# Start-up of the graph kernel: order of the first loads, and how node group 0's three edge chunks are split between gather, vector, scalar and tensor engines

A Trainium2 kernel in raw Bass, reviewed for correctness before it was run.

## The reference

~~~python
import numpy as np
import jax
import jax.numpy as jnp
def _softmax(x, axis=-1):
    return jax.nn.softmax(x, axis=axis)
def _gelu(x):
    return jax.nn.gelu(x, approximate=True)
def _silu(x):
    return jax.nn.silu(x)
def _sigmoid(x):
    return jax.nn.sigmoid(x)
def _layernorm(x, axis=-1, eps=1e-05):
    m = jnp.mean(x, axis=axis, keepdims=True)
    v = jnp.var(x, axis=axis, keepdims=True)
    return (x - m) / jnp.sqrt(v + eps)
def _scatter_add(tgt, idx, src, axis=0):
    return tgt.at[idx].add(src)
def _segment_sum(src, seg, n):
    return jax.ops.segment_sum(src, seg, n)
kernel_name = 'mk_gnn_resnorm_d1_gnn_r32_854637'
def setup_inputs(seed: int=0):
    np.random.seed(seed)
    _w = jnp.asarray
    def _rec_inputs():
        import jax
        import jax.numpy as jnp
        _gk = jax.random.key(seed)
        x = -0.000202 + 1 * jax.random.normal(jax.random.fold_in(_gk, 1), (50000, 128), jnp.float32)
        src = jax.random.randint(jax.random.fold_in(_gk, 2), (25000,), 0, 50000, jnp.int32)
        dst = jax.random.randint(jax.random.fold_in(_gk, 3), (25000,), 0, 50000, jnp.int32)
        _o = jnp.argsort(dst, stable=True)
        src = src[_o]
        dst = dst[_o]
        edge_attr_128 = -5.16925e-05 + 1.00005 * jax.random.normal(jax.random.fold_in(_gk, 11), (25000, 128), jnp.float32)
        return (x, src, dst, edge_attr_128)
    x, src, dst, edge_attr_128 = _rec_inputs()
    def _L0_gnn_setup():
        import jax, jax.numpy as jnp
        import numpy as np
        N_NODES = 50000
        N_EDGES = 25000
        D = 128
        key = jax.random.key(seed)
        ks = jax.random.split(key, 6)
        node_feat = jax.random.normal(ks[0], (N_NODES, D), dtype=jnp.float32)
        edge_index = jax.random.randint(ks[1], (2, N_EDGES), 0, N_NODES, dtype=jnp.int64)
        edge_attr = jax.random.normal(ks[2], (N_EDGES, D), dtype=jnp.float32)
        W1 = jax.random.normal(ks[3], (D, 2 * D), dtype=jnp.float32) * (1.0 / np.sqrt(D))
        b1 = jnp.zeros((2 * D,), dtype=jnp.float32)
        W2 = jax.random.normal(ks[4], (2 * D, D), dtype=jnp.float32) * (1.0 / np.sqrt(2 * D))
        b2 = jnp.zeros((D,), dtype=jnp.float32)
        return {'node_feat': node_feat, 'edge_index': edge_index, 'edge_attr': edge_attr, 'W1': W1, 'b1': b1, 'W2': W2, 'b2': b2}
    _L0_gnn_all = _L0_gnn_setup()
    _L0_gnn_in = {k: v for k, v in _L0_gnn_all.items() if k in ('W1', 'b1', 'W2', 'b2')}
    del _L0_gnn_all
    return {'x': x, 'src': src, 'dst': dst, 'edge_attr_128': edge_attr_128, 'L0_gnn_W1': _L0_gnn_in['W1'], 'L0_gnn_b1': _L0_gnn_in['b1'], 'L0_gnn_W2': _L0_gnn_in['W2'], 'L0_gnn_b2': _L0_gnn_in['b2']}
def reference(x, src, dst, edge_attr_128, L0_gnn_W1, L0_gnn_b1, L0_gnn_W2, L0_gnn_b2):
    import jax
    import jax.numpy as jnp
    def _L0_gnn_ref(node_feat, edge_index, edge_attr, W1, b1, W2, b2):
        import jax, jax.numpy as jnp
        import numpy as np
        N_NODES = 50000
        N_EDGES = 25000
        D = 128
        src = edge_index[0]
        dst = edge_index[1]
        msg = jax.nn.relu(node_feat[src] + edge_attr)
        agg = jax.ops.segment_sum(msg, dst, num_segments=node_feat.shape[0])
        h = node_feat + agg
        h = jax.nn.relu(h @ W1 + b1) @ W2 + b2
        return jax.nn.relu(h)
    edge_index = jnp.stack([src, dst])
    x = _layernorm(x + _L0_gnn_ref(x, edge_index, edge_attr_128, L0_gnn_W1, L0_gnn_b1, L0_gnn_W2, L0_gnn_b2), axis=-1)
    return x
_drawn_inputs = setup_inputs
def setup_inputs(seed=0):
    import zlib
    import numpy as np
    out = dict(_drawn_inputs(seed))
    spreads = {'L0_gnn_b1': (0.0, 0.1), 'L0_gnn_b2': (0.0, 0.1)}
    factors = {}
    for name, (base, spread) in spreads.items():
        noise = np.random.default_rng([zlib.crc32(name.encode()), seed]).standard_normal(out[name].shape)
        drawn = base * np.exp(spread * noise) if base else spread * noise
        out[name] = jnp.asarray(drawn.astype(out[name].dtype))
    for name, factor in factors.items():
        out[name] = (out[name] * factor).astype(out[name].dtype)
    return out
~~~

## The kernel before

This version passed the check below.

Parts that the change does not touch are left out, as marked.

~~~python
import concourse.bass as bass
from concourse import mybir
from contextlib import ExitStack
FP32 = mybir.dt.float32
FP32R = mybir.dt.float32r
INT32 = mybir.dt.int32
ALU = mybir.AluOpType
ACT = mybir.ActivationFunctionType
AX_X = mybir.AxisListType.X
LN_EPS = 1e-5
T = 4
G = 128 * T
P0 = [0, 44, 86, 128]
K = len(P0) - 1
WP = max(P0[k + 1] - P0[k] for k in range(K))
EW = 128
ORDER = [1, 2, 0]
LT = 3
LP0 = [0, 56, 112]
LK = len(LP0) - 1
LP = LP0[-1]
LW = max(LP0[k + 1] - LP0[k] for k in range(LK))
ROWS = 125
CHECKED = 30
FAR = float(1 << 20)
EB, XB, ZB, YB, SB = 6, 6, 6, 4, 4
X_FIRST, X_AHEAD = 2, 5
GATHER_AHEAD = 3
ACT_TILES = 1
EA_FIRST, EA_AHEAD = 2, 5
FIRST_CHUNKS = 5
SECOND = {1: (0, P0[1]), 2: (0, 128), 3: (0, 128), 4: (P0[2], 128)}
NEXT = (3, 4)
PARTS = {0: [slice(0, 2), slice(2, 3)], 1: [slice(0, len(NEXT))], 2: [slice(1, 3), slice(0, 1)], 3: [slice(0, 2), slice(2, 3)]}
WHOLE = {2: 0, 3: 1}
def partitions(g, c):
    return LP if g == c["LAST"] else 128
def tiles(g, c):
    return LT if g == c["LAST"] else T
def windows(g, c):
    return LK if g == c["LAST"] else K
def parts(g, c):
    return PARTS.get(g, [slice(0, windows(g, c))])
def parts_to(g, c):
    return sum(len(parts(i, c)) for i in range(g))
def halves_to(g, c):
    return sum(len(parts(i, c)) - (i in WHOLE) for i in range(g))
def loads_to(slot, g, first, c):
    return 16 * sum(len(NEXT) if i == 1 else windows(i, c) for i in range(slot, g + 1, EB) if i >= first)
def rows(dram, g, c):
    t = tiles(g, c)
    return dram[g * G:g * G + partitions(g, c) * t, :].rearrange("(p t) d -> p t d", t=t)
def window_starts(nc, g, c):
    _, starts = nc.values_load_multi_w_load_instructions(
        c["starts_row"][0:1, bass.ds(g, 1), 0:K].rearrange("a g k -> a (g k)"), engines=(mybir.EngineType.SP,),
        min_val=0, max_val=c["LAST_WINDOW"],
        skip_runtime_bounds_check_because="prepare clamps every start to the last window, and sums of row and count are not negative")
    return starts
def start_x(sp, x, g, slot, c):
    sp.dma_start(c["x_sb"][0:partitions(g, c), slot, 0:tiles(g, c), :], rows(x, g, c)).then_inc(c["x_loaded"][slot], 16)
def start_edge_attr(sp, edge_attr, starts, slot, ks, c):
    for k in ks:
        sp.dma_start(c["pre_msg"][:, slot, k, :], edge_attr[bass.ds(starts[k], EW), :]).then_inc(c["ea_loaded"][slot], 16)
def start_gather(nc, x, g, k, loaded, c):
    nc.gpsimd.indirect_dma_start(
        out=c["x_src"][:, g % EB, k, :], out_offset=None, in_=x,
        in_offset=bass.IndirectOffsetOnAxis(ap=c["src_of"][:, g, k:k + 1], axis=0)).then_inc(loaded, 16)
def start_window(nc, pairs, k, c):
    nc.gpsimd.indirect_dma_start(
        out=c["window"][:, k, :, :].rearrange("g e a -> g (e a)"), out_offset=None, in_=pairs,
        in_offset=bass.IndirectOffsetOnAxis(ap=c["window_start_i"][:, k:k + 1], axis=0)).then_inc(c["window_loaded"][k], 16)
def start_first_gather(nc, x, k, c):
    loaded = c["first_loaded"][2 if k in NEXT else 0 if k < 2 else 1]
    g, place = (1, k - NEXT[0]) if k in NEXT else (0, k)
    nc.gpsimd.indirect_dma_start(
        out=c["x_src"][:, g, place, :], out_offset=None, in_=x,
        in_offset=bass.IndirectOffsetOnAxis(ap=c["first_pairs"][:, k, 0:1], axis=0)).then_inc(loaded, 16)
def first_nodes(tile, k):
    return tile.rearrange("p (t q) -> p t q", t=T)[:, :, P0[k]:]
def select_first(nc, k, c):
    return nc.vector.tensor_scalar(first_nodes(c["first_sel"][:, k, :], k), first_nodes(c["node_in_group"], k),
                                   c["first_dst"][:, k:k + 1], None, ALU.is_equal).then_inc(c["first_sel_ready"], 1)
def second_nodes(tile, k):
    return tile.rearrange("p (t q) -> p t q", t=T)[:, :, SECOND[k][0]:SECOND[k][1]]
def select_second(nc, k, c):
    return nc.vector.tensor_scalar(second_nodes(c["second_sel"][:, k - 1, :], k), second_nodes(c["node_in_group"], k),
                                   c["first_dst"][:, k:k + 1], -float(G), ALU.subtract, ALU.is_equal).then_inc(c["first_sel_ready"], 1)
def target_nodes(nc, dve, k, ps, c):
    dve.wait_ge(c["dst_T_ready"], ORDER.index(k) + 1)
    return nc.vector.tensor_tensor(c["dst_of"][:, :, k], ps, c["node_row"][:, k, :], ALU.subtract)
def turn_window(nc, pe, k, src_ps, dst_ps, c):
    GROUPS = c["GROUPS"]
    pe.wait_ge(c["window_loaded"][k], 16)
    nc.tensor.transpose(src_ps, c["window"][:, k, :, 0], c["ident"][0:GROUPS, 0:GROUPS]).then_inc(c["src_T_ready"], 1)
    nc.tensor.transpose(dst_ps, c["window"][:, k, :, 1], c["ident"][0:GROUPS, 0:GROUPS]).then_inc(c["dst_T_ready"], 1)
def prepare(nc, x, edge_attr, dst, pairs, w1, b1, w2, b2, c, sb, sem):
    edges, = dst.shape
    ROW = edges // ROWS
    GROUPS, LAST_WINDOW, HC = c["GROUPS"], c["LAST_WINDOW"], c["HC"]
    FIRST_OF_LAST = c["LAST"] * G
    last_first = [FIRST_OF_LAST + LT * LP0[min(k, LK)] for k in range(K + 1)]
    assert ROWS * ROW == edges and max(ROWS, GROUPS) <= 128
    ident, eps_col, b2_sb, node_in_range = c["ident"], c["eps_col"], c["b2_sb"], c["node_in_range"]
    range_node = c["range_node"]
    prep_ps = c["prep_ps"]
# ... lines 106 to 118 left out
    dst_next = sb("dst_next", [ROWS, 1], INT32)
    first_pairs, first_dst = c["first_pairs"], c["first_dst"]
    dst_rows_f = sb("dst_rows_f", [ROWS, ROW + 1])
    unsorted = sb("unsorted", [ROWS, ROW - 1])
# ... lines 123 to 134 left out
    next_cleared = sem("next_cleared")
    first_loaded = sem("first_loaded")
    next_loaded = sem("next_loaded")
    pairs_loaded = sem("pairs_loaded")
    more_pairs_loaded = sem("more_pairs_loaded")
    first_dst_ready = c["first_dst_ready"]
    weights_loaded = c["weights_loaded"]
    pool_consts = c["pool_consts"]
    ident_ready = sem("ident_ready")
    vec = sem("vec")
    eps_ready = sem("eps_ready")
    dst_f_ready = sem("dst_f_ready")
    row_of_ready = sem("row_of_ready")
    row_holds_ready = sem("row_holds_ready")
    row_found = sem("row_found")
    start_ready = c["start_ready"]
    starts_ready = sem("starts_ready")
    starts_summed = c["starts_summed"]
    flags_ready = c["flags_ready"]
    flags_summed = sem("flags_summed")
    def prepare_sync(sp):
        sp.dma_start(dst_rows[:, :], dst.rearrange("(r e) -> r e", e=ROW)).then_inc(dst_loaded, 16)
        sp.wait_ge(next_cleared, 1)
        sp.dma_start(dst_next[0:ROWS - 1, :], bass.AP(dst.tensor, ROW, [[ROW, ROWS - 1], [1, 1]]),
                     allow_slow_non_contiguous=True).then_inc(next_loaded, 16)
        sp.dma_start(first_pairs[:, 1:FIRST_CHUNKS, :], pairs[EW:FIRST_CHUNKS * EW, :].rearrange("(k p) a -> p k a", p=EW),
                     allow_slow_non_contiguous=True).then_inc(more_pairs_loaded, 16)
        start_x(sp, x, 0, 0, c)
        for k in range(K):
            sp.dma_start(c["pre_msg"][:, 0, k, :], edge_attr[k * EW:(k + 1) * EW, :]).then_inc(c["ea_loaded"][0], 16)
        sp.dma_start(c["w1_sb"][:, :], w1).then_inc(weights_loaded, 16)
        sp.dma_start(c["w2_sb"][:, :, :], w2.rearrange("(c p) n -> p c n", p=128)).then_inc(weights_loaded, 16)
        for h in range(HC):
            sp.dma_start(c["b1_sb"][:, h:h + 1], b1[h * 128:(h + 1) * 128].rearrange("(p a) -> p a", a=1)).then_inc(weights_loaded, 16)
        sp.dma_start(b2_sb[:, 0, :], b2.rearrange("(a n) -> a n", a=1).to_broadcast([128, b2.shape[0]])).then_inc(weights_loaded, 16)
        start_x(sp, x, 1, 1, c)
        for k in NEXT:
            sp.dma_start(c["pre_msg"][:, 1, k - NEXT[0], :], edge_attr[k * EW:(k + 1) * EW, :]).then_inc(c["ea_loaded"][1], 16)
    def prepare_gpsimd(pool):
        nc.gpsimd.iota(row_of[:, :], pattern=[[0, 1]], base=0, channel_multiplier=1,
                       allow_small_or_imprecise_dtypes=True).then_inc(pool_consts, 1)
        nc.gpsimd.iota(node_row[:, :, :], pattern=[[0, K + 1], [G, GROUPS]], base=0, channel_multiplier=0,
                       allow_small_or_imprecise_dtypes=True).then_inc(pool_consts, 1)
        nc.gpsimd.iota(range_node[:, :], pattern=[[0, K + 1]], base=0, channel_multiplier=G,
                       allow_small_or_imprecise_dtypes=True).then_inc(pool_consts, 1)
        nc.gpsimd.memset(ident[:, :], 0.0).then_inc(pool_consts, 1)
        pool.wait_ge(pool_consts, 4)
        nc.gpsimd.affine_select(out=ident[:, :], in_=ident[:, :], compare_op=ALU.not_equal, fill=1.0,
                                base=0, pattern=[[-1, 128]], channel_multiplier=1).then_inc(ident_ready, 1)
        nc.gpsimd.iota(node_in_range[:, 0, :].rearrange("p (t q) -> p t q", t=T), pattern=[[1, T], [T, WP]], base=0,
                       channel_multiplier=0, allow_small_or_imprecise_dtypes=True).then_inc(pool_consts, 1)
        nc.gpsimd.iota(c["node_in_last"][:, 0, :].rearrange("p (t q) -> p t q", t=LT), pattern=[[1, LT], [LT, LW]], base=0,
                       channel_multiplier=0, allow_small_or_imprecise_dtypes=True).then_inc(pool_consts, 1)
        nc.gpsimd.iota(c["node_in_group"][:, :].rearrange("p (t q) -> p t q", t=T), pattern=[[1, T], [T, 128]], base=0,
                       channel_multiplier=0, allow_small_or_imprecise_dtypes=True).then_inc(pool_consts, 1)
        pool.wait_ge(pairs_loaded, 16)
        start_first_gather(nc, x, 0, c)
        pool.wait_ge(more_pairs_loaded, 16)
        start_first_gather(nc, x, 1, c)
        start_first_gather(nc, x, 2, c)
        start_first_gather(nc, x, NEXT[0], c)
        pool.wait_ge(start_ready, 1)
        start_window(nc, pairs, ORDER[0], c)
        start_first_gather(nc, x, NEXT[1], c)
        pool.wait_ge(start_ready, 2)
        start_window(nc, pairs, ORDER[1], c)
    chain = [0]
    def link(dve, ins):
# ... lines 203 to 214 left out
    def check_ends(dve):
        count_before(dve, K, K)
        link(dve, first_edge(K))
        nc.vector.scalar_tensor_tensor(violations[0:GROUPS, 0:K], edge_start[:, 1:K + 1], -float(EW), window_start[:, :],
                                       ALU.add, ALU.is_gt)
        nc.vector.tensor_tensor(violations[0:GROUPS, K + 2:K + 4], edge_start[:, 0:2], second_bounds[:, 0:2], ALU.is_lt)
# ... lines 221 to 231 left out
    def prepare_vector(dve):
# ... lines 233 to 238 left out
        link(dve, nc.vector.memset(second_bounds[:, 2:4], FAR))
        for i, bound in enumerate((EW, 2 * EW, NEXT[1] * EW, (NEXT[1] + 1) * EW)):
            last = nc.vector.memset(second_bounds[0:2, i:i + 1], float(bound))
        link(dve, last)
# ... lines 243 to 255 left out
        link(dve, last)
        dve.wait_ge(first_loaded, 16)
        link(dve, nc.vector.tensor_tensor(first_of[:, :], dst_first[:, :], lowest[:, :], ALU.min))
        link(dve, nc.vector.tensor_scalar(row_before[:, 1, :], node_row[0:ROWS, 1, :], first_of[:, 0:1], None, ALU.is_gt))
        dve.wait_ge(next_loaded, 16)
        link(dve, nc.vector.tensor_tensor(next_of[:, :], dst_next[:, :], highest[:, :], ALU.max))
        def mark_rows(k):
            nc.vector.scalar_tensor_tensor(row_holds[:, k, :], node_row[0:ROWS, k, :], next_of[:, 0:1], row_before[:, k, :],
                                           ALU.is_le, ALU.mult).then_inc(row_holds_ready, 1)
        mark_rows(1)
        nc.vector.tensor_scalar(row_before[:, 2:K + 1, :], node_row[0:ROWS, 2:K + 1, :], first_of[:, 0:1], None, ALU.is_gt)
        link(dve, nc.vector.tensor_scalar(row_before[:, 0, :], node_row[0:ROWS, 0, :], first_of[:, 0:1], None, ALU.is_gt))
        for k in ORDER[1:] + [K]:
            mark_rows(k)
        dve.wait_ge(dst_f_ready, 1)
        link(dve, nc.vector.tensor_tensor(unsorted[:, :], dst_rows_f[:, 1:ROW], dst_rows_f[:, 2:ROW + 1], ALU.is_gt))
        for i, k in enumerate(ORDER):
            count_before(dve, k, i)
            nc.vector.scalar_tensor_tensor(window_start_i[:, k:k + 1], found_ps[k][:, 0:1], in_row[:, k:k + 1],
                                           last_window[:, :], ALU.add, ALU.min).then_inc(start_ready, 1)
        for k in ORDER:
            last = first_edge(k)
        link(dve, last)
        nc.vector.tensor_scalar(window_start[:, :], edge_start[:, 0:K], float(LAST_WINDOW), None, ALU.min).then_inc(starts_ready, 1)
    def prepare_scalar(act):
        act.dma_start(dst_first[:, :], bass.AP(dst.tensor, 0, [[ROW, ROWS], [1, 1]]),
                      allow_slow_non_contiguous=True).then_inc(first_loaded, 16)
        act.dma_start(first_pairs[:, 0, :], pairs[0:EW, :]).then_inc(pairs_loaded, 16)
        act.wait_ge(eps_ready, 1)
        nc.scalar.activation(table_mark[:, :], eps_col[:, :], ACT.Sqrt)
        act.wait_ge(dst_loaded, 16)
        nc.scalar.activation(dst_rows_f[:, 1:ROW + 1], dst_rows[:, :], ACT.Copy).then_inc(dst_f_ready, 1)
        act.wait_ge(pairs_loaded, 16)
        act.wait_ge(more_pairs_loaded, 16)
        nc.scalar.activation(first_dst[:, :], first_pairs[:, :, 1], ACT.Copy).then_inc(first_dst_ready, 1)
    def prepare_tensor(pe):
        pe.wait_ge(dst_f_ready, 1)
        pe.wait_ge(row_of_ready, 1)
        for i, k in enumerate(ORDER):
            pe.wait_ge(row_holds_ready, i + 1)
            nc.tensor.matmul(found_ps[k], row_holds[:, k, :], dst_rows_f[:, 0:ROW + 1], start=True, stop=True).then_inc(row_found, 1)
        pe.wait_ge(ident_ready, 1)
        pe.wait_ge(c["x_loaded"][0], 16)
        for t in range(T):
            nc.tensor.matmul(c["hT_ps"][:, t, :], c["x_sb"][:, 0, t, :], ident[:, :], is_transpose=True,
                             start=(t == 0), stop=False, skip_group_check=True)
        pe.wait_ge(starts_ready, 1)
        for k in range(K):
            last = nc.tensor.matmul(starts_ps[:, k * GROUPS:(k + 1) * GROUPS], window_start[:, k:k + 1],
# ... lines 305 to 310 left out
def main_path(nc, x, pairs, edge_attr, out, c, sb, sem, checks):
    D = x.shape[1]
    GROUPS, LAST, HC = c["GROUPS"], c["LAST"], c["HC"]
    ident, eps_col, b2_sb, node_in_range = c["ident"], c["eps_col"], c["b2_sb"], c["node_in_range"]
    w1_sb, b1_sb, w2_sb = c["w1_sb"], c["b1_sb"], c["w2_sb"]
    src_of, dst_of = c["src_of"], c["dst_of"]
    hT_ps, h1T_ps, h2_ps = c["hT_ps"], c["h1T_ps"], c["h2_ps"]
# ... lines 318 to 320 left out
    def sum_bank(g):
        return bank_of[g].rearrange("p (t n) -> p t n", t=T) if g in bank_of else hT_ps
    x_sb, pre_msg, x_loaded, ea_loaded = c["x_sb"], c["pre_msg"], c["x_loaded"], c["ea_loaded"]
    x_src, sel = c["x_src"], c["sel"]
    msg_hi = sb("msg_hi", [128, EB, K, D], FP32R)
    msg_lo = sb("msg_lo", [128, EB, K, D], FP32R)
    msg_whole = sb("msg_whole", [128, len(WHOLE), D])
    hT = sb("hT", [128, T, 128])
    h1T = sb("h1T", [128, HC, T, 128])
# ... lines 330 to 341 left out
    msg_hi_ready = sem("msg_hi_ready")
    msg_lo_ready = sem("msg_lo_ready")
    hT_summed = sem("hT_summed")
    hT_copied = sem("hT_copied")
# ... lines 346 to 362 left out
    def main_sync(sp):
# ... lines 364 to 367 left out
        def load_ea(g):
            starts = window_starts(nc, g, c)
            if g >= EB:
                sp.wait_ge(msg_lo_ready, parts_to(g - EB + 1, c))
            start_edge_attr(sp, edge_attr, starts, g % EB, range(windows(g, c)), c)
        def store(g):
            if g < LAST - 2:
                sp.wait_ge(y_ready, g + 1)
            else:
                sp.wait_ge(y_pool_ready, g - (LAST - 2) + 1)
            if g == LAST - 1:
                sp.wait_ge(last_y_act_ready, 1)
            sp.dma_start(rows(out, g, c), y[:, g % YB, :, :]).then_inc(out_stored[g % YB], 16)
        sp.wait_ge(c["weights_loaded"], 16 * (3 + HC))
        sp.wait_ge(c["starts_row_ready"], 1)
        for g in range(EA_FIRST, EA_AHEAD):
# ... lines 384 to 399 left out
    def main_gpsimd(pool):
        pool.wait_ge(c["start_ready"], K)
        start_window(nc, pairs, 0, c)
        for g in (2, 3):
            for i, ks in enumerate(parts(g, c)):
                for k in range(ks.start, ks.stop):
                    if g == 2:
                        pool.wait_ge(c["src_of_ready"], ORDER.index(k) + 1)
                    start_gather(nc, x, g, k, c["first_loaded"][2 * g + i], c)
        for g in range(4, GROUPS):
            back = g - GATHER_AHEAD
# ... lines 411 to 425 left out
    def main_vector(dve):
        def select(g):
            in_range, width = (c["node_in_last"], LT * LW) if g == LAST else (node_in_range, T * WP)
            n = windows(g, c)
            nc.vector.tensor_tensor(sel[:, g % EB, 0:n, 0:width], in_range[:, :, :].to_broadcast([128, n, width]),
                                    dst_of[:, g:g + 1, 0:n].rearrange("p a k -> p k a").to_broadcast([128, n, width]),
                                    ALU.is_equal).then_inc(sel_ready, 1)
        def edge_attr_there(g):
            dve.wait_ge(ea_loaded[g % EB], loads_to(g % EB, g, 0, c))
        def add_edge_attr(g, i=0):
# ... lines 436 to 438 left out
            if g < 4:
                dve.wait_ge(c["first_loaded"][2 * g + i], 16 * (ks.stop - ks.start))
            else:
                dve.wait_ge(xsrc_loaded[g % EB], loads_to(g % EB, g, 4, c))
            nc.vector.tensor_tensor(pre_msg[:, g % EB, ks, :], pre_msg[:, g % EB, ks, :], x_src[:, g % EB, ks, :],
                                    ALU.add).then_inc(sum_ready, 1)
        def low_part(g, i=0):
            ks = parts(g, c)[i]
            dve.wait_ge(msg_hi_ready, halves_to(g, c) + i + 1)
            nc.vector.scalar_tensor_tensor(msg_lo[:, g % EB, ks, :], pre_msg[:, g % EB, ks, :], 0.0,
                                           msg_hi[:, g % EB, ks, :].bitcast(FP32), ALU.max, ALU.subtract).then_inc(msg_lo_ready, 1)
        def whole_part(g):
            ks = parts(g, c)[1]
            dve.wait_ge(sum_ready, parts_to(g, c) + 2)
            nc.vector.tensor_scalar(msg_whole[:, WHOLE[g], :], pre_msg[:, g % EB, ks.start, :], 0.0, None,
                                    ALU.max).then_inc(msg_lo_ready, 1)
        def add_bias(g):
            p, n = partitions(g, c), tiles(g, c)
            dve.wait_ge(h2_summed, g + 1)
            nc.vector.tensor_tensor(h2[0:p, g % 2, 0:n, :], h2_ps[g % 2][0:p, 0:n, :], b2_sb[0:p, :, :].to_broadcast([p, n, D]),
                                    ALU.add).then_inc(h2_ready, 1)
        def z_free(g):
# ... lines 461 to 475 left out
            dve.wait_ge(stats_ready, g + 1)
            for t in range(tiles(g, c)):
                if t == 1 and g >= 1 and inside(g + 3):
                    edge_attr_there(g + 3)
                last = nc.vector.bn_aggr(mean_var[0:p, g % SB, t, :], stats[0:p, g % SB, t, :])
            last.then_inc(var_ready, 1)
        def reciprocal(g):
            p, n = partitions(g, c), tiles(g, c)
            dve.wait_ge(std_ready, g + 1)
            nc.vector.reciprocal(rstd[0:p, g % SB, 0:n], std[0:p, g % SB, 0:n]).then_inc(rstd_ready, 1)
        def shifts(g):
            p, n = partitions(g, c), tiles(g, c)
            dve.wait_ge(rstd_ready, g + 1)
            nc.vector.scalar_tensor_tensor(shift[0:p, g % SB, 0:n], mean_var[0:p, g % SB, 0:n, 0], -1.0, rstd[0:p, g % SB, 0:n],
                                           ALU.mult, ALU.mult).then_inc(shift_ready, 1)
        dve.wait_ge(c["pool_consts"], 7)
        dve.wait_ge(c["first_dst_ready"], 1)
        select_first(nc, 2, c)
        select_first(nc, 0, c)
        select_first(nc, 1, c)
        add_edge_attr(0, 0)
        add_edge_attr(0, 1)
        low_part(0, 0)
        low_part(0, 1)
        select_second(nc, 1, c)
        select_second(nc, 2, c)
        target_nodes(nc, dve, ORDER[0], dst_ps[ORDER[0]], c).then_inc(targets_ready, 1)
        select_second(nc, 3, c)
        select_second(nc, 4, c)
        add_edge_attr(1)
        low_part(1)
        checks["check_order"](dve)
        checks["check_ends"](dve)
        for k in ORDER[1:]:
            target_nodes(nc, dve, k, dst_ps[k], c).then_inc(targets_ready, 1)
        dve.wait_ge(targets_ready, K)
        select(2)
        add_bias(0)
        add_edge_attr(2, 0)
        add_x(0)
        low_part(2, 0)
        add_edge_attr(2, 1)
        whole_part(2)
        select(3)
# ... lines 520 to 522 left out
        add_bias(1)
        low_part(3, 0)
        add_edge_attr(3, 1)
        whole_part(3)
# ... lines 527 to 531 left out
        for g in range(2, LAST):
            add_bias(g)
            if inside(g + 2):
                low_part(g + 2)
            add_x(g)
            if inside(g - 2):
# ... lines 538 to 565 left out
        last.then_inc(last_y_dve_ready, 1)
    def main_scalar(act):
        def source_nodes(k):
            act.wait_ge(c["src_T_ready"], ORDER.index(k) + 1)
            nc.scalar.activation(src_of[:, :, k], src_ps[k], ACT.Copy).then_inc(c["src_of_ready"], 1)
        def high_part(g, i=0):
            ks = parts(g, c)[i]
            act.wait_ge(sum_ready, parts_to(g, c) + i + 1)
            nc.scalar.activation(msg_hi[:, g % EB, ks, :], pre_msg[:, g % EB, ks, :], ACT.Relu).then_inc(msg_hi_ready, 1)
        def copy_hT(g):
            p, n = partitions(g, c), tiles(g, c)
            act.wait_ge(hT_summed, g + 1)
            nc.scalar.activation(hT[:, 0:n, 0:p], sum_bank(g)[:, 0:n, 0:p], ACT.Copy).then_inc(hT_copied, 1)
        def hidden(g, h):
            p, n = partitions(g, c), tiles(g, c)
            act.wait_ge(h1_summed, g * HC + h + 1)
            nc.scalar.activation(h1T[:, h, 0:n, 0:p], h1T_ps[h][:, 0:n, 0:p], ACT.Relu, bias=b1_sb[:, h:h + 1]).then_inc(h1_ready, 1)
        def deviation(g):
            p, n = partitions(g, c), tiles(g, c)
            act.wait_ge(var_ready, g + 1)
            nc.scalar.activation(std[0:p, g % SB, 0:n], mean_var[0:p, g % SB, 0:n, 1], ACT.Sqrt, bias=eps_col[0:p, :]).then_inc(std_ready, 1)
        def y_free(g):
            if g >= YB:
                act.wait_ge(out_stored[g % YB], (g // YB) * 16)
        def normalize(g, t):
            p = partitions(g, c)
            if t == 0:
                act.wait_ge(shift_ready, g + 1)
            elif t == T - 1 and g < LAST - 3:
                y_free(g + 1)
# ... lines 596 to 598 left out
        high_part(0, 1)
        act.wait_ge(c["starts_summed"], 1)
        nc.scalar.activation(c["starts_row"][:, :, 0:K].rearrange("a g k -> a k g"),
                             c["prep_ps"][0][0:1, 0:K * GROUPS].rearrange("a (k g) -> a k g", k=K),
# ... lines 603 to 648 left out
    def main_tensor(pe):
# ... lines 650 to 657 left out
        def sum_messages(g, only=None):
            bounds, n = (LP0, LT) if g == LAST else (P0, T)
            if g in bank_of:
                pe.wait_ge(sel_ready, g - 1)
            for i, ks in enumerate(parts(g, c)):
                if only not in (None, i):
                    continue
                pe.wait_ge(msg_lo_ready, parts_to(g, c) + i + 1)
                for k in range(ks.start, ks.stop):
                    p0, p1 = bounds[k], bounds[k + 1]
                    width = LW if g == LAST else WP
                    cols = sel[:, g % EB, k, 0:n * width].rearrange("p (t q) -> p t q", t=n)[:, :, 0:p1 - p0]
                    final = i == len(parts(g, c)) - 1 and k == ks.stop - 1
                    if g in WHOLE and i == 1:
                        last = nc.tensor.matmul(sum_bank(g)[:, 0:n, p0:p1], msg_whole[:, WHOLE[g], :], cols.bitcast(FP32),
                                                start=False, stop=final, skip_group_check=True)
                        continue
                    for part in (msg_hi, msg_lo):
                        last = nc.tensor.matmul(sum_bank(g)[:, 0:n, p0:p1], part[:, g % EB, k, :], cols,
                                                start=False, stop=final, skip_group_check=True)
            if only in (None, len(parts(g, c)) - 1):
                last.then_inc(hT_summed, 1)
        def sum_first(part, k, final=False):
            return nc.tensor.matmul(hT_ps[:, :, P0[k]:], part[:, 0, k, :], first_nodes(c["first_sel"][:, k, :], k),
                                    start=False, stop=final, skip_group_check=True)
        def sum_second(k, final=False):
            g, place = (1, k - NEXT[0]) if k in NEXT else (0, k)
            q0, q1 = SECOND[k]
            for part in (msg_hi, msg_lo):
                last = nc.tensor.matmul(sum_bank(1)[:, :, q0:q1], part[:, g, place, :], second_nodes(c["second_sel"][:, k - 1, :], k),
                                        start=False, stop=final, skip_group_check=True)
            return last
        def hidden_sum(g):
            p, n = partitions(g, c), tiles(g, c)
            pe.wait_ge(hT_copied, g + 1)
            for h in range(HC):
                if h == 1 and inside(g - 2):
                    pe.wait_ge(h2_ready, g - 1)
                nc.tensor.matmul(h1T_ps[h][:, 0:n, 0:p], w1_sb[:, h * 128:(h + 1) * 128], hT[:, 0:n, 0:p],
                                 start=True, stop=True).then_inc(h1_summed, 1)
        def output_sum(g, h):
            p = partitions(g, c)
            pe.wait_ge(h1_ready, g * HC + h + 1)
            for t in range(tiles(g, c)):
                last = nc.tensor.matmul(h2_ps[g % 2][0:p, t, :], h1T[:, h, t, 0:p], w2_sb[:, h, :],
                                        start=(h == 0 and t == 0), stop=(h == HC - 1), skip_group_check=True)
            if h == HC - 1:
                last.then_inc(h2_summed, 1)
        pe.wait_ge(msg_hi_ready, 1)
        pe.wait_ge(c["first_sel_ready"], 3)
        sum_first(msg_hi, 0)
        sum_first(msg_hi, 1)
        pe.wait_ge(msg_lo_ready, 1)
        sum_first(msg_lo, 0)
        sum_first(msg_lo, 1)
        pe.wait_ge(msg_lo_ready, 2)
        sum_first(msg_hi, 2)
        sum_first(msg_lo, 2, final=True).then_inc(hT_summed, 1)
        turn_x(1)
        pe.wait_ge(c["starts_row_ready"], 1)
        turn_window(nc, pe, ORDER[0], src_ps[ORDER[0]], dst_ps[ORDER[0]], c)
        pe.wait_ge(c["weights_loaded"], 16 * (3 + HC))
        hidden_sum(0)
        pe.wait_ge(c["first_sel_ready"], 5)
        sum_second(1)
        sum_second(2)
        output_sum(0, 0)
        pe.wait_ge(c["src_of_ready"], 1)
        pe.wait_ge(targets_ready, 1)
        turn_window(nc, pe, ORDER[1], src_ps[ORDER[1]], dst_ps[ORDER[1]], c)
        pe.wait_ge(c["first_sel_ready"], 7)
        pe.wait_ge(msg_lo_ready, parts_to(2, c))
        sum_second(3)
        sum_second(4, final=True).then_inc(hT_summed, 1)
        pe.wait_ge(c["src_of_ready"], 2)
        pe.wait_ge(targets_ready, 2)
        turn_window(nc, pe, ORDER[2], src_ps[ORDER[2]], dst_ps[ORDER[2]], c)
        output_sum(0, 1)
        for g in (1, 2):
            hidden_sum(g)
            if g == 1:
                pe.wait_ge(targets_ready, K)
                pe.wait_ge(c["flags_ready"], 1)
            else:
                pe.wait_ge(c["src_of_ready"], 3)
            turn_x(g + 1)
# ... lines 744 to 756 left out
def stores_landed(sp, c):
    for slot in range(YB):
        sp.wait_ge(c["out_stored"][slot], 16 * len(range(slot, c["GROUPS"], YB)))
def general_path(nc, x, pairs, edge_attr, out, h_dram, c, sb, sem):
    nodes, D = x.shape
    edges = edge_attr.shape[0]
    HC = c["w2_sb"].shape[1]
    ET = 125
    NT = 125
    EDGE_TILES, NODE_TILES = edges // ET, nodes // NT
    assert EDGE_TILES * ET == edges and NODE_TILES * NT == nodes
    SKIP = float(1 << 20)
# ... lines 769 to 830 left out
    with nc.Block(no_gpsimd_drain=True) as block:
        @block.sync
        def _(sp):
            stores_landed(sp, c)
            sp.dma_start(h_dram.rearrange("(a b) d -> a (b d)", b=NT), x.rearrange("(a b) d -> a (b d)", b=NT)).then_inc(copied, 16)
            def load_edges(first):
                sp.dma_start(src_dst[:, :], pairs[bass.ds(first, ET), :]).then_inc(edges_loaded, 16)
                sp.dma_start(ea[:, :], edge_attr[bass.ds(first, ET), :]).then_inc(edges_loaded, 16)
            load_edges(0)
# ... lines 840 to 881 left out
        def _(dve):
# ... lines 883 to 905 left out
            with dve.Fori(0, NODE_TILES) as i:
                n = i + 1
                dve.wait_ge(tile_loaded, n * 32)
                dve.wait_ge(h2_summed, n)
                nc.vector.tensor_tensor(h2[:, :], h2_ps[0:NT, 0, :], c["b2_sb"][0:NT, 0, :], ALU.add).then_inc(h2_ready, 1)
                dve.wait_ge(h2_ready, n)
                nc.vector.scalar_tensor_tensor(z[:, :], h2[:, :], 0.0, x_sb[:, :], ALU.max, ALU.add).then_inc(z_ready, 1)
# ... lines 913 to 921 left out
        @block.scalar
        def _(act):
            with act.Fori(0, NODE_TILES) as i:
                n = i + 1
                act.wait_ge(hT_ready, n)
                nc.scalar.activation(hT[:, :], hT_ps[:, 0, 0:NT], ACT.Copy).then_inc(hT_copied, 1)
                act.wait_ge(h1_summed, n)
                for k in range(HC):
                    last = nc.scalar.activation(h1T[:, k, :], h1_ps[:, k, 0:NT], ACT.Relu, bias=c["b1_sb"][:, k:k + 1])
                last.then_inc(h1_ready, 1)
                act.wait_ge(var_ready, n)
                nc.scalar.activation(std[:, :], mean_var[:, 1:2], ACT.Sqrt, bias=c["eps_col"][0:NT, :]).then_inc(std_ready, 1)
        @block.tensor
        def _(pe):
            with pe.Fori(0, EDGE_TILES) as i:
                n = i + 1
                pe.wait_ge(dst_f_ready, n)
                nc.tensor.matmul(dst_row_ps[0:ET, 0:ET], dst_col_f[:, 0:1].to_broadcast([ET, ET]), c["ident"][0:ET, 0:ET],
                                 start=True, stop=True).then_inc(dst_row_ready, 1)
                pe.wait_ge(same_ready, n)
                pe.wait_ge(msg_ready, n)
                nc.tensor.matmul(msg_ps[0:ET, 0:D], same[:, :], msg[:, :], start=True, stop=True).then_inc(msg_summed, 1)
            with pe.Fori(0, NODE_TILES) as i:
# ... lines 945 to 952 left out
                for k in range(HC):
                    last = nc.tensor.matmul(h2_ps[0:NT, 0, :], h1T[:, k, :], c["w2_sb"][:, k, :], start=(k == 0), stop=(k == HC - 1))
                last.then_inc(h2_summed, 1)
def gnn_resnorm_kernel(nc, x, dst, pairs, edge_attr, w1, b1, w2, b2, out, h_dram):
    nodes, D = x.shape
    edges = edge_attr.shape[0]
    hidden = w1.shape[1]
    HC = hidden // 128
    GROUPS = -(-nodes // G)
    assert D == 128 and HC * 128 == hidden and nodes == (GROUPS - 1) * G + LP * LT
    ctx = ExitStack()
    with ctx:
        def sb(name, shape, dt=FP32):
            return ctx.enter_context(nc.sbuf_tensor(name, shape, dt))
        def pb(name, shape, dt=FP32):
            return ctx.enter_context(nc.psum_tensor(name, shape, dt))
        def sem(name):
            return ctx.enter_context(nc.semaphore(name))
        c = dict(
            GROUPS=GROUPS, LAST=GROUPS - 1, LAST_WINDOW=edges - EW, HC=HC,
# ... lines 973 to 975 left out
            b1_sb=sb("b1_sb", [128, HC]),
            w2_sb=sb("w2_sb", [128, HC, D]),
            b2_sb=sb("b2_sb", [128, 1, D]),
            node_in_range=sb("node_in_range", [128, 1, T * WP]),
            node_in_last=sb("node_in_last", [128, 1, LT * LW]),
            node_in_group=sb("node_in_group", [128, T * 128]),
            node_row=sb("node_row", [128, K + 1, GROUPS]),
            first_pairs=sb("first_pairs", [EW, FIRST_CHUNKS, 2], INT32),
            first_dst=sb("first_dst", [EW, FIRST_CHUNKS]),
            second_sel=sb("second_sel", [EW, len(SECOND), T * 128], FP32R),
# ... lines 986 to 1023 left out
        with nc.Block(no_gpsimd_drain=True) as block:
# ... lines 1025 to 1036 left out
            @block.scalar
            def _(act):
                first["scalar"](act)
                then["scalar"](act)
# ... lines 1041 to 1052 left out
def kernel(**inputs):
# ... lines 1054 to 1069 left out
    for name, a in laid.items():
        a = _np.ascontiguousarray(a)
        arrays[f"in_{name}_dram"] = a
        args.append(nc.dram_tensor(f"in_{name}_dram", a.shape, _mybir.dt.from_np(a.dtype), kind="ExternalInput").ap())
    shape = inputs["x"].shape
    out = nc.dram_tensor("out_dram", shape, _mybir.dt.float32, kind="ExternalOutput").ap()
    h_dram = nc.dram_tensor("h_dram", shape, _mybir.dt.float32, kind="Internal").ap()
# ... lines 1077 to 1080 left out
~~~

## The change

The change lets the first 128-edge chunk of group 0 run ahead of the other two, so that message work starts as soon as one gather has landed. `PARTS[0]` becomes one chunk followed by two, the gather semaphores follow the same split, and the vector and tensor programs handle chunk 0 completely before chunks 1 and 2. The edge-pair loads that feed the gathers are issued earlier. The second weight matrix, the biases and group 1's inputs are held back until the first gather has landed, so that they do not compete with it.

~~~diff
--- before.py
+++ after.py
@@ -30,9 +30,9 @@
 EA_FIRST, EA_AHEAD = 2, 5
 FIRST_CHUNKS = 5
 SECOND = {1: (0, P0[1]), 2: (0, 128), 3: (0, 128), 4: (P0[2], 128)}
 NEXT = (3, 4)
-PARTS = {0: [slice(0, 2), slice(2, 3)], 1: [slice(0, len(NEXT))], 2: [slice(1, 3), slice(0, 1)], 3: [slice(0, 2), slice(2, 3)]}
+PARTS = {0: [slice(0, 1), slice(1, 3)], 1: [slice(0, len(NEXT))], 2: [slice(1, 3), slice(0, 1)], 3: [slice(0, 2), slice(2, 3)]}
 WHOLE = {2: 0, 3: 1}
 def partitions(g, c):
     return LP if g == c["LAST"] else 128
 def tiles(g, c):
@@ -69,9 +69,9 @@
     nc.gpsimd.indirect_dma_start(
         out=c["window"][:, k, :, :].rearrange("g e a -> g (e a)"), out_offset=None, in_=pairs,
         in_offset=bass.IndirectOffsetOnAxis(ap=c["window_start_i"][:, k:k + 1], axis=0)).then_inc(c["window_loaded"][k], 16)
 def start_first_gather(nc, x, k, c):
-    loaded = c["first_loaded"][2 if k in NEXT else 0 if k < 2 else 1]
+    loaded = c["first_loaded"][2 if k in NEXT else 0 if k < 1 else 1]
     g, place = (1, k - NEXT[0]) if k in NEXT else (0, k)
     nc.gpsimd.indirect_dma_start(
         out=c["x_src"][:, g, place, :], out_offset=None, in_=x,
         in_offset=bass.IndirectOffsetOnAxis(ap=c["first_pairs"][:, k, 0:1], axis=0)).then_inc(loaded, 16)
@@ -153,24 +153,25 @@
     flags_ready = c["flags_ready"]
     flags_summed = sem("flags_summed")
     def prepare_sync(sp):
         sp.dma_start(dst_rows[:, :], dst.rearrange("(r e) -> r e", e=ROW)).then_inc(dst_loaded, 16)
+        sp.dma_start(first_pairs[:, 1:FIRST_CHUNKS, :], pairs[EW:FIRST_CHUNKS * EW, :].rearrange("(k p) a -> p k a", p=EW),
+                     allow_slow_non_contiguous=True).then_inc(more_pairs_loaded, 16)
         sp.wait_ge(next_cleared, 1)
         sp.dma_start(dst_next[0:ROWS - 1, :], bass.AP(dst.tensor, ROW, [[ROW, ROWS - 1], [1, 1]]),
                      allow_slow_non_contiguous=True).then_inc(next_loaded, 16)
-        sp.dma_start(first_pairs[:, 1:FIRST_CHUNKS, :], pairs[EW:FIRST_CHUNKS * EW, :].rearrange("(k p) a -> p k a", p=EW),
-                     allow_slow_non_contiguous=True).then_inc(more_pairs_loaded, 16)
         start_x(sp, x, 0, 0, c)
         for k in range(K):
             sp.dma_start(c["pre_msg"][:, 0, k, :], edge_attr[k * EW:(k + 1) * EW, :]).then_inc(c["ea_loaded"][0], 16)
         sp.dma_start(c["w1_sb"][:, :], w1).then_inc(weights_loaded, 16)
-        sp.dma_start(c["w2_sb"][:, :, :], w2.rearrange("(c p) n -> p c n", p=128)).then_inc(weights_loaded, 16)
+        sp.wait_ge(c["first_loaded"][0], 16)
         for h in range(HC):
             sp.dma_start(c["b1_sb"][:, h:h + 1], b1[h * 128:(h + 1) * 128].rearrange("(p a) -> p a", a=1)).then_inc(weights_loaded, 16)
-        sp.dma_start(b2_sb[:, 0, :], b2.rearrange("(a n) -> a n", a=1).to_broadcast([128, b2.shape[0]])).then_inc(weights_loaded, 16)
         start_x(sp, x, 1, 1, c)
         for k in NEXT:
             sp.dma_start(c["pre_msg"][:, 1, k - NEXT[0], :], edge_attr[k * EW:(k + 1) * EW, :]).then_inc(c["ea_loaded"][1], 16)
+        sp.dma_start(c["w2_sb"][:, :, :], w2.rearrange("(c p) n -> p c n", p=128)).then_inc(weights_loaded, 16)
+        sp.dma_start(b2_sb[:, 0, :], b2.rearrange("(a n) -> a n", a=1).to_broadcast([128, b2.shape[0]])).then_inc(weights_loaded, 16)
     def prepare_gpsimd(pool):
         nc.gpsimd.iota(row_of[:, :], pattern=[[0, 1]], base=0, channel_multiplier=1,
                        allow_small_or_imprecise_dtypes=True).then_inc(pool_consts, 1)
         nc.gpsimd.iota(node_row[:, :, :], pattern=[[0, K + 1], [G, GROUPS]], base=0, channel_multiplier=0,
@@ -277,11 +278,11 @@
             last = first_edge(k)
         link(dve, last)
         nc.vector.tensor_scalar(window_start[:, :], edge_start[:, 0:K], float(LAST_WINDOW), None, ALU.min).then_inc(starts_ready, 1)
     def prepare_scalar(act):
+        act.dma_start(first_pairs[:, 0, :], pairs[0:EW, :]).then_inc(pairs_loaded, 16)
         act.dma_start(dst_first[:, :], bass.AP(dst.tensor, 0, [[ROW, ROWS], [1, 1]]),
                       allow_slow_non_contiguous=True).then_inc(first_loaded, 16)
-        act.dma_start(first_pairs[:, 0, :], pairs[0:EW, :]).then_inc(pairs_loaded, 16)
         act.wait_ge(eps_ready, 1)
         nc.scalar.activation(table_mark[:, :], eps_col[:, :], ACT.Sqrt)
         act.wait_ge(dst_loaded, 16)
         nc.scalar.activation(dst_rows_f[:, 1:ROW + 1], dst_rows[:, :], ACT.Copy).then_inc(dst_f_ready, 1)
@@ -493,10 +494,10 @@
         select_first(nc, 2, c)
         select_first(nc, 0, c)
         select_first(nc, 1, c)
         add_edge_attr(0, 0)
+        low_part(0, 0)
         add_edge_attr(0, 1)
-        low_part(0, 0)
         low_part(0, 1)
         select_second(nc, 1, c)
         select_second(nc, 2, c)
         target_nodes(nc, dve, ORDER[0], dst_ps[ORDER[0]], c).then_inc(targets_ready, 1)
@@ -705,14 +706,14 @@
                 last.then_inc(h2_summed, 1)
         pe.wait_ge(msg_hi_ready, 1)
         pe.wait_ge(c["first_sel_ready"], 3)
         sum_first(msg_hi, 0)
-        sum_first(msg_hi, 1)
         pe.wait_ge(msg_lo_ready, 1)
         sum_first(msg_lo, 0)
+        pe.wait_ge(msg_lo_ready, 2)
+        sum_first(msg_hi, 1)
+        sum_first(msg_hi, 2)
         sum_first(msg_lo, 1)
-        pe.wait_ge(msg_lo_ready, 2)
-        sum_first(msg_hi, 2)
         sum_first(msg_lo, 2, final=True).then_inc(hT_summed, 1)
         turn_x(1)
         pe.wait_ge(c["starts_row_ready"], 1)
         turn_window(nc, pe, ORDER[0], src_ps[ORDER[0]], dst_ps[ORDER[0]], c)
~~~

## The check

The check is the build for the chip, then a run in the instruction-level simulator with its race detector on. The run must end, and the outputs must be finite and agree with the reference within bounds. The ways it can end:

A. it passes
B. a data race: two accesses to the same memory (SBUF, PSUM or DRAM) that nothing orders, a PSUM bank conflict among them
C. a semaphore race: a wait that different increments can meet, or an increment or clear that is not ordered with a wait and can change what the wait sees
D. deadlock or hang: instructions wait on each other for ever, whether the build finds the cycle, the simulator stops, or the run times out
E. NaN or inf turns up in an output or on the way
F. wrong values: finite, but they differ from the reference by more than the check allows
G. a read of memory that was never written or still holds another tile's data, or an access out of bounds
H. the build refuses the kernel: no space, an operand or instruction that the hardware rules do not allow, or a check of the builder such as low-precision accumulation
I. the chip stops the program with an error

## The review, before the run

**Gather semaphores.** `0 if k < 1 else 1` puts chunk 0 on `first_loaded[0]` (total 16) and chunks 1 and 2 on `first_loaded[1]` (total 32). `add_edge_attr` waits for `16 * (ks.stop - ks.start)`. With the new `PARTS[0]` that is 16 for part 0 and 32 for part 1. Both waits need the full total, so no partial count from two DMAs in flight can meet them. `NEXT` stays on index 2, and groups 2 and 3 use indices 4 to 7.

**The new SP wait.** `sp.wait_ge(c["first_loaded"][0], 16)` is the place that deserves the least trust, because SP now waits on Pool.
- Gather 0 needs Pool's constants and `pool.wait_ge(pairs_loaded, 16)`. That load is now the first instruction in `prepare_scalar`, so it needs nothing from SP.
- Pool's next wait, `more_pairs_loaded`, comes after gather 0, and its DMA is issued by SP before this wait.
- The `next_cleared` wait was there before, and no moved DMA lies on the path to that clear.
- `dst_rows`, `dst_next`, x group 0 and all three edge_attr chunks are issued before the wait, so vector and tensor preparation do not depend on what follows it.
- No cycle is found. Only one DMA increments this semaphore.

**Moved loads.** `more_pairs` writes `first_pairs[:, 1:FIRST_CHUNKS, :]` and the ACT load writes chunk 0, so the bytes are disjoint. Gathers 1 and later wait for `more_pairs_loaded`, and the `first_dst` copy waits for both loads. `next_cleared` protects `dst_next` only, and that load is still behind its wait.

**Weights.** There are still 1 + 1 + HC + 1 DMAs on `weights_loaded`. The visible waits ask for `16 * (3 + HC)`, which is the full total, so the order inside does not matter. `b1_sb` is read after `h1_summed` and `b2_sb` after `h2_summed`, both behind PE's weights wait.

**Vector against Scalar.** The vector order is now add(0,0), low(0,0), add(0,1), low(0,1).
- low(0,0) needs `msg_hi_ready` 1. `high_part(0, 0)` supplies it after `sum_ready` 1, which add(0,0) has already raised.
- low(0,1) needs `msg_hi_ready` 2, which follows `sum_ready` 2 from add(0,1).
- Scalar never needs the second sum before it gives the first high part, so there is no deadlock.
- The wait through Scalar also orders Vector's own write of `pre_msg` before its read.

**Tensor engine.** `sum_first(msg_hi, 0)` needs only part 0, and `msg_hi_ready` 1 covers exactly that. `msg_hi` chunk 1 belongs to part 1 now, and its matmul has moved behind `pe.wait_ge(msg_lo_ready, 2)`. `low_part(0, 1)` itself waited for `msg_hi_ready` 2, so both halves of chunks 1 and 2 are written. Leaving the old order would have raced; the new one does not. `first_sel_ready` 3 still covers all three selections.

**Counts downstream.** Group 0 still has two parts, so `parts_to` and `halves_to` are unchanged. `sum_second` waits for `parts_to(2, c)` = 3 and the slot-reuse waits keep their meaning. `sum_second(1)` and `sum_second(2)` read group 0's chunks after `msg_lo_ready` 2.

**PSUM.** The transposes of x open the `hT_ps` bank, and every `sum_first` has `start=False`. As the Trainium skill's PSUM page states, such matmuls add where the bits are set, so their order is free. The last instruction is still `sum_first(msg_lo, 2, final=True)` with the `hT_summed` increment, and Scalar's `copy_hT(0)` waits for it. No new engine touches the bank.

**Numerics and build.** The same six products go into the sum, and only the fp32 rounding order differs. Chunk 1 over columns 44 onward and chunk 2 over 86 onward are still all present. No tensor was added, and the new one-chunk and two-chunk slices are ordinary access patterns.

Chances: A 93%, B 2%, C 1%, D 2%, E 0.3%, F 0.7%, G 0.5%, H 0.4%, I 0.1%.

Forecast: A

## The result

The version passed the check. It also gave the right result on a Trainium2 chip.

## An earlier try

An earlier version of this change failed with a semaphore race:

~~~text
SemaphoreRace: SP (I-62) waits for semaphore $115 first_loaded0 >= 16, which can be met by Pool (I-2673) (incremented it to 16) and also by Pool (I-2677) (incremented it to 32): on hardware the wait may pass after either.
~~~

From that version to this one:

~~~diff
--- before.py
+++ after.py
@@ -25,19 +25,19 @@
 FAR = float(1 << 20)
 EB, XB, ZB, YB, SB = 6, 6, 6, 4, 4
 X_FIRST, X_AHEAD = 2, 5
 GATHER_AHEAD = 3
 ACT_TILES = 1
 EA_FIRST, EA_AHEAD = 2, 5
 FIRST_CHUNKS = 5
 SECOND = {1: (0, P0[1]), 2: (0, 128), 3: (0, 128), 4: (P0[2], 128)}
 NEXT = (3, 4)
-PARTS = {0: [slice(0, 2), slice(2, 3)], 1: [slice(0, len(NEXT))], 2: [slice(1, 3), slice(0, 1)], 3: [slice(0, 2), slice(2, 3)]}
+PARTS = {0: [slice(0, 1), slice(1, 3)], 1: [slice(0, len(NEXT))], 2: [slice(1, 3), slice(0, 1)], 3: [slice(0, 2), slice(2, 3)]}
 WHOLE = {2: 0, 3: 1}
 def partitions(g, c):
     return LP if g == c["LAST"] else 128
 def tiles(g, c):
     return LT if g == c["LAST"] else T
 def windows(g, c):
     return LK if g == c["LAST"] else K
 def parts(g, c):
     return PARTS.get(g, [slice(0, windows(g, c))])
@@ -64,19 +64,19 @@
 def start_gather(nc, x, g, k, loaded, c):
     nc.gpsimd.indirect_dma_start(
         out=c["x_src"][:, g % EB, k, :], out_offset=None, in_=x,
         in_offset=bass.IndirectOffsetOnAxis(ap=c["src_of"][:, g, k:k + 1], axis=0)).then_inc(loaded, 16)
 def start_window(nc, pairs, k, c):
     nc.gpsimd.indirect_dma_start(
         out=c["window"][:, k, :, :].rearrange("g e a -> g (e a)"), out_offset=None, in_=pairs,
         in_offset=bass.IndirectOffsetOnAxis(ap=c["window_start_i"][:, k:k + 1], axis=0)).then_inc(c["window_loaded"][k], 16)
 def start_first_gather(nc, x, k, c):
-    loaded = c["first_loaded"][2 if k in NEXT else 0 if k < 2 else 1]
+    loaded = c["first_loaded"][2 if k in NEXT else 0 if k < 1 else 1]
     g, place = (1, k - NEXT[0]) if k in NEXT else (0, k)
     nc.gpsimd.indirect_dma_start(
         out=c["x_src"][:, g, place, :], out_offset=None, in_=x,
         in_offset=bass.IndirectOffsetOnAxis(ap=c["first_pairs"][:, k, 0:1], axis=0)).then_inc(loaded, 16)
 def first_nodes(tile, k):
     return tile.rearrange("p (t q) -> p t q", t=T)[:, :, P0[k]:]
 def select_first(nc, k, c):
     return nc.vector.tensor_scalar(first_nodes(c["first_sel"][:, k, :], k), first_nodes(c["node_in_group"], k),
                                    c["first_dst"][:, k:k + 1], None, ALU.is_equal).then_inc(c["first_sel_ready"], 1)
@@ -489,20 +489,20 @@
             dve.wait_ge(rstd_ready, g + 1)
             nc.vector.scalar_tensor_tensor(shift[0:p, g % SB, 0:n], mean_var[0:p, g % SB, 0:n, 0], -1.0, rstd[0:p, g % SB, 0:n],
                                            ALU.mult, ALU.mult).then_inc(shift_ready, 1)
         dve.wait_ge(c["pool_consts"], 7)
         dve.wait_ge(c["first_dst_ready"], 1)
         select_first(nc, 2, c)
         select_first(nc, 0, c)
         select_first(nc, 1, c)
         add_edge_attr(0, 0)
+        low_part(0, 0)
         add_edge_attr(0, 1)
-        low_part(0, 0)
         low_part(0, 1)
         select_second(nc, 1, c)
         select_second(nc, 2, c)
         target_nodes(nc, dve, ORDER[0], dst_ps[ORDER[0]], c).then_inc(targets_ready, 1)
         select_second(nc, 3, c)
         select_second(nc, 4, c)
         add_edge_attr(1)
         low_part(1)
         checks["check_order"](dve)
@@ -701,24 +701,24 @@
             pe.wait_ge(h1_ready, g * HC + h + 1)
             for t in range(tiles(g, c)):
                 last = nc.tensor.matmul(h2_ps[g % 2][0:p, t, :], h1T[:, h, t, 0:p], w2_sb[:, h, :],
                                         start=(h == 0 and t == 0), stop=(h == HC - 1), skip_group_check=True)
             if h == HC - 1:
                 last.then_inc(h2_summed, 1)
         pe.wait_ge(msg_hi_ready, 1)
         pe.wait_ge(c["first_sel_ready"], 3)
         sum_first(msg_hi, 0)
-        sum_first(msg_hi, 1)
         pe.wait_ge(msg_lo_ready, 1)
         sum_first(msg_lo, 0)
+        pe.wait_ge(msg_lo_ready, 2)
+        sum_first(msg_hi, 1)
+        sum_first(msg_hi, 2)
         sum_first(msg_lo, 1)
-        pe.wait_ge(msg_lo_ready, 2)
-        sum_first(msg_hi, 2)
         sum_first(msg_lo, 2, final=True).then_inc(hT_summed, 1)
         turn_x(1)
         pe.wait_ge(c["starts_row_ready"], 1)
         turn_window(nc, pe, ORDER[0], src_ps[ORDER[0]], dst_ps[ORDER[0]], c)
         pe.wait_ge(c["weights_loaded"], 16 * (3 + HC))
         hidden_sum(0)
         pe.wait_ge(c["first_sel_ready"], 5)
         sum_second(1)
         sum_second(2)
~~~

## Which parts matter

Each of these was run through the same check:

- the change without its part at lines 73 to 157 (from `loaded = c["first_loaded"][2 if k in NEXT else 0 if k < 2 else 1]`) of the kernel before: deadlocked ("DeadlockException: Deadlock detected! / simulate(): machine quiescent with 20 timeline(s) still parked — deadlock: /   core 0 I-2675: parked on SemWait { wait: SyncWait { sync_type: semaphore, id: 150, ant_name: Some("more_pairs_loaded"), wait_mode: sem_ge_imm, wait_value: Some(16), wait_reg: None }, receive_overhead_ns: 8 }")
- the change without its part at lines 166 to 173 (from `sp.dma_start(c["w2_sb"][:, :, :], w2.rearrange("(c p) n -> p c n", p=1`) of the kernel before: passed the check
- the change without its part at lines 281 to 283 (from `act.dma_start(dst_first[:, :], bass.AP(dst.tensor, 0, [[ROW, ROWS], [1`) of the kernel before: passed the check

## Why

**The wait on SP.** `sp.wait_ge(c["first_loaded"][0], 16)` is sound because `0 if k < 1 else 1` leaves one gather on that semaphore, so 16 is its full total. The earlier try decides this. It already had the wait on SP but still used `0 if k < 2 else 1`, so chunks 0 and 1 shared the semaphore and it ended at 32. The detector named both Pool increments, to 16 and to 32, as able to meet the wait. The cure gave chunk 0 a semaphore of its own and changed `PARTS[0]` to match.

In the code shown, no instruction that SP issues after this wait reads gathered rows. The wait holds loads back; it does not protect data. The check refuses an ambiguous wait all the same.

**Table and semaphores together.** `add_edge_attr` asks for `16 * (ks.stop - ks.start)`. That is 16 for part 0 and 32 for part 1, which equals what the two semaphores receive. Changing only one of the two lines would break it. With the new `PARTS[0]` and the old `k < 2`, part 1 would wait for 32 on a semaphore that only chunk 2 raises, to 16 (not run alone).

**No cycle through Pool.** Gather 0 waits for `pairs_loaded`, whose load ACT issues. The shown Pool code before it needs nothing that SP issues after its wait. The load for `more_pairs_loaded` stands before that wait in SP's program, so gathers 1 and later can pass Pool's wait on it.

**The run that deadlocked.** Leaving out lines 73 to 157 removed the insertion of the `more_pairs_loaded` load before the `next_cleared` wait. By line count, the deletion of the old load, at lines 160 and 161, stayed. The load was then in neither place.

In code order, Pool issues gather 0, then meets `pool.wait_ge(more_pairs_loaded, 16)`, then would issue gather 1. ACT meets its own wait on the same semaphore before it writes `first_dst`. No instruction is left to raise it. The message names that semaphore but no engine. The run shows what half of a move does; it does not test the `k < 1` line alone.

**Messages into the matmuls.** Chunk 1 of `msg_hi` now belongs to part 1, so `msg_hi_ready` 1 no longer covers it. `sum_first(msg_hi, 1)` moved behind `pe.wait_ge(msg_lo_ready, 2)`. `low_part(0, 1)` itself waits for `msg_hi_ready` 2, so both halves are written by then. In its old place the matmul would have read chunk 1 with nothing to order it (not run).

On Vector, `low_part(0, 0)` needs only the first sum, so moving it up is safe. Putting `low_part(0, 1)` before `add_edge_attr(0, 1)` would hang: the earlier instruction waits for a high part that needs the later one's sum (not run).

**PSUM.** All six `sum_first` calls have `start=False`, after transposes that begin with `start=(t == 0)`. The Trainium skill's PSUM page says such matmuls add where the bit is set, so their order does not matter beyond rounding. The last one still raises `hT_summed`.

**What is optional.** Without lines 166 to 173, which hold the wait on SP and the later `w2` and `b2` loads, the check passed. Without lines 281 to 283, the order of ACT's two loads, it also passed. Neither is needed for a right result. `weights_loaded` is awaited at its full total `16 * (3 + HC)`, so the order of its loads is free.

**Not settled.** No run isolates the new matmul order or the Vector order, and no timing is shown.

## On a chip

This version also gave the right result on a Trainium2 chip, as reported with the result, so one thing that stays open is other completion orders of the DMAs than the ones that occurred. The code covers the changed waits by awaiting each DMA semaphore at its full total, and the Trainium skill's DMA page says that only the full count means all data has landed.

## The review in hindsight

The forecast was right. The deciding step was taking the wait on SP as the place of least trust and closing it twice. The review followed Pool's program up to gather 0 for a cycle, and then found that "Only one DMA increments this semaphore."

The second point is exactly what the earlier try lacked, and it was settled by reading the `k < 1` expression against the list of gathers. The review also saw why the matmul on chunk 1 of `msg_hi` had to move: "Leaving the old order would have raced; the new one does not." No run shown tests its first half, but that follows from `PARTS[0]` and the waits; the passing check bears out the second half.

The check that the moved load stands before the new wait was also to the point. The run that left half of that move out, so that by line count the load stood nowhere, deadlocked on `more_pairs_loaded`; it tests that the load is there, not its place before the wait. No real flaw is seen in the review.

## What to carry to other kernels

When a new wait is put on an existing semaphore, list every instruction that raises it and compare the wait with the total. A wait for 16 on a semaphore that two DMAs raise to 32, with nothing to hold the second back until the first has landed, is refused as a race, even when the waiter reads no data from either. When chunks are regrouped, change the grouping table, the choice of semaphore and each consumer's wait together. When a load is moved, check that it still stands exactly once, because a wait whose load is gone parks the engines for ever.
